# A change to a kernel

A Trainium2 kernel in raw Bass. Each change is traced through the code before it is run; then its result is given, and at the end why.

## The kernel

This version passes the check below.

~~~python
import concourse.bass as bass
from concourse import mybir
from contextlib import ExitStack
def adaln_ffn_kernel(nc, x, cond, w0, b0, w1, b1, w2, b2, weight, bias_k, base_w, router_w, lora_a, lora_b, out):
    f32, f32r = mybir.dt.float32, mybir.dt.float32r
    ALU, ACT, AX = mybir.AluOpType, mybir.ActivationFunctionType, mybir.AxisListType
    B, C, D = x.shape
    P = 128
    PAR = P // C
    NT = B // PAR
    NC = D // P
    K = weight.shape[0]
    E, _, R = lora_a.shape
    ER = E * R
    NW = D + ER + E
    LW = ER + E
    SCALING = 32 / 16
    BANK = 512
    HALF = NC // 2
    XR = 4
    WS = 4
    TOP = 2
    OG = BANK // NT
    x_t = x.rearrange("(t b) c d -> t (b c) d", b=PAR)
    out_t = out.rearrange("(t b) c d -> t (b c) d", b=PAR)
    bias_dram = nc.dram_tensor("bias_rows", [NT, PAR * C], f32)
    ctx = ExitStack()
    with ctx:
        def sb(name, shape, dt=f32):
            return ctx.enter_context(nc.sbuf_tensor(name, shape, dt))
        def sem(name):
            return ctx.enter_context(nc.semaphore(name))
        w_hi = sb("w_hi", [P, NC, NW], f32r)
        w_lo = sb("w_lo", [P, NC, NW], f32r)
        lb_hi = sb("lb_hi", [ER, D], f32r)
        lb_lo = sb("lb_lo", [ER, D], f32r)
        agg = sb("agg", [P, NT, C])
        x_sb = sb("x_sb", [P, XR, D])
        bias_sb = sb("bias_sb", [P, XR, P])
        x_hi = sb("x_hi", [P, 2, D], f32r)
        x_lo = sb("x_lo", [P, 2, D], f32r)
        a_raw = sb("a_raw", [P, XR, P])
        a_hi = sb("a_hi", [P, 2, P], f32r)
        a_lo = sb("a_lo", [P, 2, P], f32r)
        y_sum = sb("y_sum", [P, 2, BANK])
        y_hi = sb("y_hi", [P, 2, D], f32r)
        y_lo = sb("y_lo", [P, 2, D], f32r)
        out_sb = sb("out_sb", [P, 2, D])
        logits = sb("logits", [P, E])
        neg_max = sb("neg_max", [P, 1])
        beats = sb("beats", [P, E, 2 * E])
        ties = sb("ties", [P, E, E])
        earlier = sb("earlier", [P, E, E])
        rank = sb("rank", [P, E])
        chosen = sb("chosen", [P, E])
        exps = sb("exps", [P, E])
        picked = sb("picked", [P, E])
        total = sb("total", [P, 1])
        inv_total = sb("inv_total", [P, 1])
        gate = sb("gate", [P, E])
        mid = sb("mid", [P, ER])
        mid_hi = sb("mid_hi", [ER, P], f32r)
        mid_lo = sb("mid_lo", [ER, P], f32r)
        w_stage = sb("w_stage", [P, WS, D])
        la_raw = sb("la_raw", [P, NC, E, R])
        lb_raw = out_sb[:, 0, :]
        rw_raw = out_sb[0:E, 1, :]
        mixk = sb("mixk", [K, C, C])
        ident = sb("ident", [P, P])
        cond_sb = sb("cond_sb", [P, P])
        cond_t = sb("cond_t", [P, P])
        w0_sb, w1_sb = sb("w0_sb", [P, P]), sb("w1_sb", [P, P])
        w2_sb = sb("w2_sb", [P, K])
        b0_sb, b1_sb = sb("b0_sb", [P, 1]), sb("b1_sb", [P, 1])
        b2_sb = sb("b2_sb", [P, K])
        h1, h2 = sb("h1", [P, P]), sb("h2", [P, P])
        att = sb("att", [P, K])
        att_nm = sb("att_nm", [P, 1])
        att_sum = sb("att_sum", [P, 1])
        att_t = sb("att_t", [K, B])
        bk_sb = sb("bk_sb", [K, C])
        bias_rows = sb("bias_rows_sb", [B, C])
        acc = [[ctx.enter_context(nc.psum_tensor(f"acc{s}{h}", [P, BANK], f32)) for h in range(2)] for s in range(2)]
        side = [ctx.enter_context(nc.psum_tensor(f"side{s}", [P, BANK], f32)) for s in range(2)]
        y_ps = [ctx.enter_context(nc.psum_tensor(f"y_ps{h}", [P, BANK], f32)) for h in range(2)]
        MT = 256
        cond_in, mlp_in, mix_in, rw_in, la_in, lb_in = (sem(n) for n in (
            "cond_in", "mlp_in", "mix_in", "rw_in", "la_in", "lb_in"))
        w_in = [sem(f"w_in{s}") for s in range(WS)]
        zeros_set, consts_set = sem("zeros_set"), sem("consts_set")
        cond_on_pe, cond_t_ready = sem("cond_on_pe"), sem("cond_t_ready")
        mlp_mm, mlp_act, att_step, att_exp = sem("mlp_mm"), sem("mlp_act"), sem("att_step"), sem("att_exp")
        att_tr, att_t_ready, bias_mm, bias_ready, bias_out = (sem(n) for n in (
            "att_tr", "att_t_ready", "bias_mm", "bias_ready", "bias_out"))
        w_tr, w_hi_set, w_lo_set = sem("w_tr"), sem("w_hi_set"), sem("w_lo_set")
        rw_tr, rw_hi_set, rw_lo_set = sem("rw_tr"), sem("rw_hi_set"), sem("rw_lo_set")
        la_hi_set, la_lo_set, lb_hi_set, lb_lo_set = (sem(n) for n in (
            "la_hi_set", "la_lo_set", "lb_hi_set", "lb_lo_set"))
        agg_mm, agg_even, agg_odd = sem("agg_mm"), sem("agg_even"), sem("agg_odd")
        x_in = [sem(f"x_in{s}") for s in range(XR)]
        mix_w_in = [sem(f"mix_w_in{s}") for s in range(XR)]
        MIX_W = 16 * (PAR + 1)
        x_hi_ready, x_lo_ready, a_hi_ready, a_lo_ready = (sem(n) for n in (
            "x_hi_ready", "x_lo_ready", "a_hi_ready", "a_lo_ready"))
        mixed, y_sum_ready, y_hi_ready, y_lo_ready = (sem(n) for n in (
            "mixed", "y_sum_ready", "y_hi_ready", "y_lo_ready"))
        main_done, route_step, exps_ready, mid_tr, mid_hi_ready, mid_lo_ready = (sem(n) for n in (
            "main_done", "route_step", "exps_ready", "mid_tr", "mid_hi_ready", "mid_lo_ready"))
        up_done, out_ready = sem("up_done"), sem("out_ready")
        out_stored = [sem(f"out_stored{s}") for s in range(2)]
        ROUTE = 12
        def from_tile(t, n):
            return t >= n if isinstance(t, int) else True
        def before_tile(t, n):
            return t < n if isinstance(t, int) else True
        def over_tiles(eng, body):
            for t in range(XR):
                body(t, t)
            with eng.Fori(1, NT // XR - 1) as i:
                for k in range(XR):
                    body(i * XR + k, k)
            for t in range(NT - XR, NT):
                body(t, t % XR)
        block = ctx.enter_context(nc.Block())
        @block.sync
        def _(sp):
            sp.dma_start(cond_sb[:, :], cond).then_inc(cond_in, 16)
            sp.dma_start(w0_sb[:, :], w0).then_inc(mlp_in, 16)
            sp.dma_start(w1_sb[:, :], w1).then_inc(mlp_in, 16)
            sp.dma_start(w2_sb[:, :], w2).then_inc(mlp_in, 16)
            sp.dma_start(b0_sb[:, :], b0.rearrange("(p a) -> p a", a=1)).then_inc(mlp_in, 16)
            sp.dma_start(b1_sb[:, :], b1.rearrange("(p a) -> p a", a=1)).then_inc(mlp_in, 16)
            sp.dma_start(b2_sb[:, :], b2.partition_broadcast(P)).then_inc(mlp_in, 16)
            sp.dma_start(mixk[:, :, :], weight.rearrange("k o i a -> k o (i a)")).then_inc(mix_in, 16)
            sp.dma_start(bk_sb[:, :], bias_k).then_inc(mix_in, 16)
            for g in range(D // P):
                if g >= WS:
                    sp.wait_ge(w_tr, 2 * (g - WS + 1))
                sp.dma_start(w_stage[:, g % WS, :], base_w[g * P:(g + 1) * P, :]).then_inc(w_in[g % WS], 16)
            def mixing_weights(t, k):
                for b in range(PAR):
                    part = slice(b * C, (b + 1) * C)
                    sp.dma_start(a_raw[part, k, part], agg[part, t, :]).then_inc(mix_w_in[k], 16)
                sp.dma_start(bias_sb[:, k, :], bias_dram[t, :].partition_broadcast(P)).then_inc(mix_w_in[k], 16)
            def load(t, k):
                sp.wait_ge(out_ready, 2 * (t - XR) + 2)
                sp.dma_start(x_sb[:, k, :], x_t[t, :, :]).then_inc(x_in[k], 16)
                mixing_weights(t, k)
            for k in range(XR):
                sp.dma_start(x_sb[:, k, :], x_t[k, :, :]).then_inc(x_in[k], 16)
            sp.wait_ge(bias_ready, 1)
            sp.dma_start(bias_dram.rearrange("t (b c) -> (t b) c", b=PAR), bias_rows[:, :]).then_inc(bias_out, 16)
            sp.wait_ge(bias_out, 16)
            sp.wait_ge(agg_even, C // OG)
            sp.wait_ge(agg_odd, C // OG)
            sp.wait_ge(zeros_set, 3)
            for k in range(XR):
                mixing_weights(k, k)
            with sp.Fori(1, NT // XR) as i:
                for k in range(XR):
                    load(i * XR + k, k)
        @block.gpsimd
        def _(pool):
            nc.gpsimd.memset(ident[:, :], 0.0).then_inc(zeros_set, 1)
            nc.gpsimd.memset(earlier[:, :, :], 1.0).then_inc(zeros_set, 1)
            nc.gpsimd.memset(a_raw[:, :, :], 0.0).then_inc(zeros_set, 1)
            pool.wait_ge(zeros_set, 3)
            nc.gpsimd.affine_select(out=ident[:, :], in_=ident[:, :], compare_op=ALU.not_equal, fill=1.0,
                                    base=0, pattern=[[-1, P]], channel_multiplier=1).then_inc(consts_set, 1)
            nc.gpsimd.affine_select(out=earlier[:, :, :], in_=earlier[:, :, :], compare_op=ALU.is_gt, fill=0.0,
                                    base=0, pattern=[[1, E], [-1, E]], channel_multiplier=0).then_inc(consts_set, 1)
            pool.wait_ge(la_in, 16 * NC)
            la_v = la_raw[:, :, :, :].rearrange("p c e r -> p c (e r)")
            nc.gpsimd.tensor_copy(w_hi[:, :, D:D + ER], la_v).then_inc(la_hi_set, 1)
            pool.wait_ge(la_hi_set, 1)
            nc.gpsimd.tensor_tensor(w_lo[:, :, D:D + ER], la_v, w_hi[:, :, D:D + ER].bitcast(f32),
                                    ALU.subtract).then_inc(la_lo_set, 1)
            pool.wait_ge(lb_in, 16)
            nc.gpsimd.tensor_copy(lb_hi[:, :], lb_raw[:, :]).then_inc(lb_hi_set, 1)
            pool.wait_ge(lb_hi_set, 1)
            nc.gpsimd.tensor_tensor(lb_lo[:, :], lb_raw[:, :], lb_hi[:, :].bitcast(f32),
                                    ALU.subtract).then_inc(lb_lo_set, 1)
        @block.tensor
        def _(pe):
            def transpose_w(g):
                pe.wait_ge(w_in[g % WS], 16 * (g // WS + 1))
                for h in range(2):
                    if g >= 2:
                        pe.wait_ge(w_lo_set, 2 * (g - 2) + h + 1)
                    for j in range(HALF):
                        c = h * HALF + j
                        last = nc.tensor.transpose(acc[g % 2][h][:, j * P:(j + 1) * P],
                                                   w_stage[:, g % WS, c * P:(c + 1) * P], ident[:, :])
                    last.then_inc(w_tr, 1)
            att_tb = att_t[:, :].rearrange("k (t b) -> k t b", b=PAR)
            def mixing_kernels(n):
                if n >= 2:
                    pe.wait_ge(agg_even, n - 1)
                    pe.wait_ge(agg_odd, n - 1)
                for j in range(OG):
                    for b in range(PAR):
                        last = nc.tensor.matmul(y_ps[n % 2][b * C:(b + 1) * C, j * NT:(j + 1) * NT],
                                                mixk[:, OG * n + j, :], att_tb[:, :, b], start=True, stop=True)
                last.then_inc(agg_mm, 1)
            pe.wait_ge(consts_set, 2)
            pe.wait_ge(cond_in, 16)
            nc.tensor.transpose(side[0][:, 0:P], cond_sb[:, :], ident[:, :]).then_inc(cond_on_pe, 1)
            transpose_w(0)
            pe.wait_ge(cond_t_ready, 1)
            pe.wait_ge(mlp_in, 16 * 6)
            nc.tensor.matmul(side[1][:, 0:P], w0_sb[:, :], cond_t[:, :], start=True, stop=True).then_inc(mlp_mm, 1)
            transpose_w(1)
            pe.wait_ge(mlp_act, 1)
            nc.tensor.matmul(side[0][:, 0:P], w1_sb[:, :], h1[:, :], start=True, stop=True).then_inc(mlp_mm, 1)
            transpose_w(2)
            pe.wait_ge(mlp_act, 2)
            nc.tensor.matmul(side[1][:, 0:K], h2[:, :], w2_sb[:, :], start=True, stop=True).then_inc(mlp_mm, 1)
            transpose_w(3)
            pe.wait_ge(att_step, 4)
            nc.tensor.transpose(side[0][0:K, 0:B], att[:, :], ident[:, :]).then_inc(att_tr, 1)
            pe.wait_ge(rw_in, 16)
            for c in range(NC):
                last = nc.tensor.transpose(side[1][:, c * E:(c + 1) * E], rw_raw[:, c * P:(c + 1) * P],
                                           ident[0:E, 0:E])
            last.then_inc(rw_tr, 1)
            pe.wait_ge(mix_in, 32)
            pe.wait_ge(att_t_ready, 1)
            nc.tensor.matmul(side[0][:, 0:C], att_t[:, :], bk_sb[:, :], start=True, stop=True).then_inc(bias_mm, 1)
            for n in range(C // OG):
                mixing_kernels(n)
                if n % 2 == 1:
                    transpose_w(4 + n // 2)
            def mix_chunk(t, k, c):
                s, h, j = k % 2, c // HALF, c % HALF
                if c == 0:
                    pe.wait_ge(x_hi_ready, t + 1)
                    pe.wait_ge(x_lo_ready, t + 1)
                    pe.wait_ge(a_hi_ready, t + 1)
                    pe.wait_ge(a_lo_ready, t + 1)
                if j == 0:
                    if isinstance(t, int) and t == 0:
                        pe.wait_ge(agg_even, C // OG)
                        pe.wait_ge(agg_odd, C // OG)
                    else:
                        pe.wait_ge(y_sum_ready, 2 * (t - 1) + h + 1)
                cols = slice(c * P, (c + 1) * P)
                o = y_ps[h][:, j * P:(j + 1) * P]
                nc.tensor.matmul(o, x_hi[:, s, cols], a_hi[:, s, :], start=True, stop=False)
                nc.tensor.matmul(o, x_hi[:, s, cols], a_lo[:, s, :], start=False, stop=False)
                last = nc.tensor.matmul(o, x_lo[:, s, cols], a_hi[:, s, :], start=False, stop=True)
                if j == HALF - 1:
                    last.then_inc(mixed, 1)
            def main_chunk(t, k, c):
                s = k % 2
                if c % HALF == 0:
                    pe.wait_ge(y_hi_ready, 2 * t + c // HALF + 1)
                    pe.wait_ge(y_lo_ready, 2 * t + c // HALF + 1)
                if c == 0 and from_tile(t, 2):
                    pe.wait_ge(out_ready, 2 * (t - 2) + 2)
                cols = slice(c * P, (c + 1) * P)
                groups = ((acc[s][0][:, :], slice(0, BANK), False), (acc[s][1][:, :], slice(BANK, 2 * BANK), False),
                          (side[s][:, 0:LW], slice(D, NW), True))
                for y, w, first, final in ((y_hi, w_hi, True, False), (y_hi, w_lo, False, False),
                                           (y_lo, w_hi, False, True)):
                    for o, wc, closes in groups:
                        last = nc.tensor.matmul(o, y[:, s, cols], w[:, c, wc], start=(c == 0 and first),
                                                stop=(closes and c == NC - 1 and final))
                if c == NC - 1:
                    last.then_inc(main_done, 1)
            def transpose_mid(t, k):
                pe.wait_ge(route_step, ROUTE * t + ROUTE)
                nc.tensor.transpose(side[k % 2][:, MT:MT + P], mid[:, :], ident[:, :]).then_inc(mid_tr, 1)
            def up(t, k):
                s = k % 2
                pe.wait_ge(mid_hi_ready, t + 1)
                pe.wait_ge(mid_lo_ready, t + 1)
                for m, w, final in ((mid_hi, lb_hi, False), (mid_hi, lb_lo, False), (mid_lo, lb_hi, True)):
                    for h in range(2):
                        last = nc.tensor.matmul(acc[s][h][:, :], m[:, :], w[:, h * BANK:(h + 1) * BANK],
                                                start=False, stop=final)
                last.then_inc(up_done, 1)
            for c in range(NC):
                mix_chunk(0, 0, c)
            pe.wait_ge(w_hi_set, 2 * NC)
            pe.wait_ge(w_lo_set, 2 * NC)
            pe.wait_ge(rw_hi_set, 1)
            pe.wait_ge(rw_lo_set, 1)
            pe.wait_ge(la_lo_set, 1)
            pe.wait_ge(lb_lo_set, 1)
            def tile(t, k):
                for c in range(NC):
                    main_chunk(t, k, c)
                    if before_tile(t, NT - 1):
                        mix_chunk(t + 1, (k + 1) % XR, c)
                    if c == 2 and from_tile(t, 1):
                        transpose_mid(t - 1, (k - 1) % XR)
                    if c == 4 and from_tile(t, 1):
                        up(t - 1, (k - 1) % XR)
            over_tiles(pe, tile)
            transpose_mid(NT - 1, (NT - 1) % XR)
            up(NT - 1, (NT - 1) % XR)
        @block.scalar
        def _(act):
            act.dma_start(rw_raw[:, :], router_w).then_inc(rw_in, 16)
            for c in range(NC):
                act.dma_start(la_raw[:, c, :, :],
                              lora_a[:, c * P:(c + 1) * P, :].rearrange("e p r -> p e r")).then_inc(la_in, 16)
            act.dma_start(lb_raw[:, :], lora_b.rearrange("e r d -> (e r) d")).then_inc(lb_in, 16)
            def take_w(g):
                for h in range(2):
                    act.wait_ge(w_tr, 2 * g + h + 1)
                    nc.scalar.activation(w_hi[:, h * HALF:(h + 1) * HALF, g * P:(g + 1) * P],
                                         acc[g % 2][h][:, :].rearrange("p (c n) -> p c n", c=HALF),
                                         ACT.Copy).then_inc(w_hi_set, 1)
            take_w(0)
            act.wait_ge(mlp_mm, 1)
            nc.scalar.activation(h1[:, :], side[1][:, 0:P], ACT.Gelu, bias=b0_sb[:, :]).then_inc(mlp_act, 1)
            take_w(1)
            act.wait_ge(mlp_mm, 2)
            nc.scalar.activation(h2[:, :], side[0][:, 0:P], ACT.Gelu, bias=b1_sb[:, :]).then_inc(mlp_act, 1)
            take_w(2)
            act.wait_ge(att_step, 2)
            nc.scalar.activation(exps[:, :], att[:, :], ACT.Exp, bias=att_nm[:, :],
                                 accum_out=att_sum[:, :]).then_inc(att_exp, 1)
            take_w(3)
            for n in range(C // OG):
                act.wait_ge(agg_mm, n + 1)
                nc.scalar.activation(agg[0:C, :, OG * n:OG * n + OG],
                                     y_ps[n % 2][0:C, :].rearrange("p (o t) -> p t o", o=OG),
                                     ACT.Copy).then_inc(agg_even, 1)
                if n % 2 == 1:
                    take_w(4 + n // 2)
            act.wait_ge(rw_tr, 1)
            nc.scalar.activation(w_hi[:, :, D + ER:NW], side[1][:, 0:NC * E].rearrange("p (c e) -> p c e", c=NC),
                                 ACT.Copy).then_inc(rw_hi_set, 1)
            def split_x(t, k):
                act.wait_ge(x_in[k], (t - k) * (16 // XR) + 16)
                if from_tile(t, 2):
                    act.wait_ge(mixed, 2 * (t - 2) + 2)
                nc.scalar.activation(x_hi[:, k % 2, :], x_sb[:, k, :], ACT.Copy).then_inc(x_hi_ready, 1)
                act.wait_ge(mix_w_in[k], (t - k) * (MIX_W // XR) + MIX_W)
                nc.scalar.activation(a_hi[:, k % 2, :], a_raw[:, k, :], ACT.Copy).then_inc(a_hi_ready, 1)
            def split_y(t, k, h):
                act.wait_ge(y_sum_ready, 2 * t + h + 1)
                if from_tile(t, 2):
                    act.wait_ge(main_done, t - 1)
                nc.scalar.activation(y_hi[:, k % 2, h * BANK:(h + 1) * BANK], y_sum[:, h, :],
                                     ACT.Copy).then_inc(y_hi_ready, 1)
            def exponents(t, k):
                act.wait_ge(route_step, ROUTE * t + 2)
                nc.scalar.activation(exps[:, :], logits[:, :], ACT.Exp, bias=neg_max[:, :]).then_inc(exps_ready, 1)
            def split_mid(t, k):
                act.wait_ge(mid_tr, t + 1)
                if from_tile(t, 1):
                    act.wait_ge(up_done, t)
                nc.scalar.activation(mid_hi[:, :], side[k % 2][:, MT:MT + P], ACT.Copy).then_inc(mid_hi_ready, 1)
            split_x(0, 0)
            split_x(1, 1)
            split_y(0, 0, 0)
            def tile(t, k):
                if from_tile(t, 1):
                    exponents(t - 1, (k - 1) % XR)
                split_y(t, k, 1)
                if before_tile(t, NT - 2):
                    split_x(t + 2, (k + 2) % XR)
                if from_tile(t, 1):
                    split_mid(t - 1, (k - 1) % XR)
                if before_tile(t, NT - 1):
                    split_y(t + 1, (k + 1) % XR, 0)
                if from_tile(t, 1):
                    store(t - 1, (k - 1) % XR)
            def store(t, k):
                act.wait_ge(out_ready, 2 * t + 2)
                act.dma_start(out_t[t, :, :], out_sb[:, k % 2, :]).then_inc(out_stored[k % 2], 16)
            over_tiles(act, tile)
            exponents(NT - 1, (NT - 1) % XR)
            split_mid(NT - 1, (NT - 1) % XR)
            store(NT - 1, (NT - 1) % XR)
            for s in range(2):
                act.wait_ge(out_stored[s], 16 * (NT // 2))
        @block.vector
        def _(dve):
            def take_w(g):
                for h in range(2):
                    dve.wait_ge(w_hi_set, 2 * g + h + 1)
                    w = (slice(None), slice(h * HALF, (h + 1) * HALF), slice(g * P, (g + 1) * P))
                    nc.vector.tensor_tensor(w_lo[w], acc[g % 2][h][:, :].rearrange("p (c n) -> p c n", c=HALF),
                                            w_hi[w].bitcast(f32), ALU.subtract).then_inc(w_lo_set, 1)
            dve.wait_ge(cond_on_pe, 1)
            nc.vector.tensor_copy(cond_t[:, :], side[0][:, 0:P]).then_inc(cond_t_ready, 1)
            take_w(0)
            take_w(1)
            take_w(2)
            dve.wait_ge(mlp_mm, 3)
            nc.vector.tensor_tensor(att[:, :], side[1][:, 0:K], b2_sb[:, :], ALU.add).then_inc(att_step, 1)
            dve.wait_ge(att_step, 1)
            nc.vector.tensor_reduce(att_nm[:, :], att[:, :], AX.X, ALU.max, negate=True).then_inc(att_step, 1)
            dve.wait_ge(att_exp, 1)
            nc.vector.reciprocal(att_sum[:, :], att_sum[:, :]).then_inc(att_step, 1)
            dve.wait_ge(att_step, 3)
            nc.vector.tensor_scalar(att[:, :], exps[:, :], att_sum[:, :], None, ALU.mult).then_inc(att_step, 1)
            dve.wait_ge(att_tr, 1)
            nc.vector.tensor_copy(att_t[:, :], side[0][0:K, 0:B]).then_inc(att_t_ready, 1)
            take_w(3)
            dve.wait_ge(bias_mm, 1)
            nc.vector.tensor_copy(bias_rows[:, :], side[0][:, 0:C]).then_inc(bias_ready, 1)
            for n in range(C // OG):
                dve.wait_ge(agg_mm, n + 1)
                nc.vector.tensor_copy(agg[C:P, :, OG * n:OG * n + OG],
                                      y_ps[n % 2][C:P, :].rearrange("p (o t) -> p t o", o=OG)).then_inc(agg_odd, 1)
                if n % 2 == 1:
                    take_w(4 + n // 2)
            dve.wait_ge(rw_hi_set, 1)
            rw = (slice(None), slice(None), slice(D + ER, NW))
            nc.vector.tensor_tensor(w_lo[rw], side[1][:, 0:NC * E].rearrange("p (c e) -> p c e", c=NC),
                                    w_hi[rw].bitcast(f32), ALU.subtract).then_inc(rw_lo_set, 1)
            def split_x(t, k):
                dve.wait_ge(x_hi_ready, t + 1)
                nc.vector.tensor_tensor(x_lo[:, k % 2, :], x_sb[:, k, :], x_hi[:, k % 2, :].bitcast(f32),
                                        ALU.subtract).then_inc(x_lo_ready, 1)
                dve.wait_ge(a_hi_ready, t + 1)
                nc.vector.tensor_tensor(a_lo[:, k % 2, :], a_raw[:, k, :], a_hi[:, k % 2, :].bitcast(f32),
                                        ALU.subtract).then_inc(a_lo_ready, 1)
            def add_bias(t, k, h):
                dve.wait_ge(mixed, 2 * t + h + 1)
                nc.vector.tensor_tensor(y_sum[:, h, :].rearrange("p (c r) -> p c r", c=HALF),
                                        y_ps[h][:, :].rearrange("p (c r) -> p c r", c=HALF),
                                        bias_sb[:, k, :].unsqueeze(1).broadcast_to([P, HALF, P]),
                                        ALU.add).then_inc(y_sum_ready, 1)
            def split_y(t, k, h):
                dve.wait_ge(y_hi_ready, 2 * t + h + 1)
                cols = slice(h * BANK, (h + 1) * BANK)
                nc.vector.tensor_tensor(y_lo[:, k % 2, cols], y_sum[:, h, :], y_hi[:, k % 2, cols].bitcast(f32),
                                        ALU.subtract).then_inc(y_lo_ready, 1)
            def route_logits(t, k):
                dve.wait_ge(main_done, t + 1)
                nc.vector.tensor_copy(logits[:, :], side[k % 2][:, ER:LW]).then_inc(route_step, 1)
                dve.wait_ge(route_step, ROUTE * t + 1)
                nc.vector.tensor_reduce(neg_max[:, :], logits[:, :], AX.X, ALU.max, negate=True).then_inc(route_step, 1)
            def route_choice(t, k):
                other = logits[:, :].unsqueeze(1).broadcast_to([P, E, E])
                own = logits[:, :].unsqueeze(2).broadcast_to([P, E, E])
                nc.vector.tensor_tensor(beats[:, :, 0:E], other, own, ALU.is_gt).then_inc(route_step, 1)
                nc.vector.tensor_tensor(ties[:, :, :], other, own, ALU.is_equal).then_inc(route_step, 1)
                dve.wait_ge(route_step, ROUTE * t + 4)
                nc.vector.tensor_tensor(beats[:, :, E:2 * E], ties[:, :, :], earlier[:, :, :],
                                        ALU.mult).then_inc(route_step, 1)
                dve.wait_ge(route_step, ROUTE * t + 5)
                nc.vector.tensor_reduce(rank[:, :], beats[:, :, :], AX.X, ALU.add).then_inc(route_step, 1)
                dve.wait_ge(route_step, ROUTE * t + 6)
                nc.vector.tensor_scalar(chosen[:, :], rank[:, :], float(TOP), None, ALU.is_lt).then_inc(route_step, 1)
            def route_weigh(t, k):
                dve.wait_ge(route_step, ROUTE * t + 7)
                dve.wait_ge(exps_ready, t + 1)
                nc.vector.tensor_tensor(picked[:, :], exps[:, :], chosen[:, :], ALU.mult).then_inc(route_step, 1)
                dve.wait_ge(route_step, ROUTE * t + 8)
                nc.vector.tensor_reduce(total[:, :], picked[:, :], AX.X, ALU.add).then_inc(route_step, 1)
                dve.wait_ge(route_step, ROUTE * t + 9)
                nc.vector.reciprocal(inv_total[:, :], total[:, :]).then_inc(route_step, 1)
                dve.wait_ge(route_step, ROUTE * t + 10)
                nc.vector.tensor_scalar(gate[:, :], picked[:, :], inv_total[:, :], SCALING,
                                        ALU.mult, ALU.mult).then_inc(route_step, 1)
                dve.wait_ge(route_step, ROUTE * t + 11)
                if from_tile(t, 1):
                    dve.wait_ge(mid_tr, t)
                nc.vector.tensor_tensor(mid[:, :].rearrange("p (e r) -> p e r", e=E),
                                        side[k % 2][:, 0:ER].rearrange("p (e r) -> p e r", e=E),
                                        gate[:, :].unsqueeze(2).broadcast_to([P, E, R]),
                                        ALU.mult).then_inc(route_step, 1)
            def split_mid(t, k):
                dve.wait_ge(mid_hi_ready, t + 1)
                nc.vector.tensor_tensor(mid_lo[:, :], side[k % 2][:, MT:MT + P], mid_hi[:, :].bitcast(f32),
                                        ALU.subtract).then_inc(mid_lo_ready, 1)
            def add_x(t, k):
                dve.wait_ge(up_done, t + 1)
                if from_tile(t, 2):
                    dve.wait_ge(out_stored[k % 2], 8 * (t - k % 2))
                for h in range(2):
                    cols = slice(h * BANK, (h + 1) * BANK)
                    nc.vector.tensor_tensor(out_sb[:, k % 2, cols], acc[k % 2][h][:, :], x_sb[:, k, cols],
                                            ALU.add).then_inc(out_ready, 1)
            split_x(0, 0)
            split_x(1, 1)
            add_bias(0, 0, 0)
            split_y(0, 0, 0)
            def tile(t, k):
                if from_tile(t, 1):
                    route_logits(t - 1, (k - 1) % XR)
                add_bias(t, k, 1)
                if from_tile(t, 1):
                    route_choice(t - 1, (k - 1) % XR)
                    route_weigh(t - 1, (k - 1) % XR)
                split_y(t, k, 1)
                if before_tile(t, NT - 2):
                    split_x(t + 2, (k + 2) % XR)
                if from_tile(t, 1):
                    split_mid(t - 1, (k - 1) % XR)
                if before_tile(t, NT - 1):
                    add_bias(t + 1, (k + 1) % XR, 0)
                    split_y(t + 1, (k + 1) % XR, 0)
                if from_tile(t, 1):
                    add_x(t - 1, (k - 1) % XR)
            over_tiles(dve, tile)
            last = (NT - 1, (NT - 1) % XR)
            route_logits(*last)
            route_choice(*last)
            route_weigh(*last)
            split_mid(*last)
            add_x(*last)
    return nc
_INS = ['x', 'cond_128', 'L0_cond_W0', 'L0_cond_b0', 'L0_cond_W1', 'L0_cond_b1', 'L0_cond_W2', 'L0_cond_b2',
        'L0_cond_weight', 'L0_cond_bias_k', 'L0_ffn_base_W', 'L0_ffn_router_W', 'L0_ffn_lora_A', 'L0_ffn_lora_B']
def kernel(**inputs):
    import numpy as np
    import concourse.bacc as bacc
    from concourse.bass_utils import run_bass_kernel_spmd
    nc = bacc.Bacc("TRN2", target_bir_lowering=False, num_devices=1)
    arrays, args = {}, []
    for name in _INS:
        a = np.ascontiguousarray(inputs[name])
        arrays[f"in_{name}"] = a
        args.append(nc.dram_tensor(f"in_{name}", a.shape, mybir.dt.from_np(a.dtype), kind="ExternalInput").ap())
    shape = inputs['x'].shape
    args.append(nc.dram_tensor("out", shape, mybir.dt.float32, kind="ExternalOutput").ap())
    adaln_ffn_kernel(nc, *args)
    r = run_bass_kernel_spmd(nc, [arrays], core_ids=[0])
    return r.results[0]["out"]
~~~

## The check

Each version is built for the chip and then run in the instruction-level simulator with its race detector on. The run must end, and the outputs must be finite and agree with the reference within bounds. A version can fail by a data race, a semaphore race, a deadlock, NaN or inf, wrong values, a read of memory that it has not written, or a refusal by the build. The simulator fills memory that was never written with NaN and refuses most reads of bytes that still belong to an earlier tile.

## Change 1, to the kernel above

~~~diff
--- before.py
+++ after.py
@@ -13,14 +13,16 @@
     E, _, R = lora_a.shape
     ER = E * R
     NW = D + ER + E
-    LW = ER + E
+    GW = -(-NW // 3 // 4) * 4
+    GROUPS = [(0, GW), (GW, 2 * GW), (2 * GW, NW)]
+    SIDE = D - 2 * GW
     SCALING = 32 / 16
     BANK = 512
     HALF = NC // 2
     XR = 4
-    WS = 4
     TOP = 2
-    OG = BANK // NT
+    OG = BANK // B
+    NA = C // PAR // OG
     x_t = x.rearrange("(t b) c d -> t (b c) d", b=PAR)
     out_t = out.rearrange("(t b) c d -> t (b c) d", b=PAR)
     bias_dram = nc.dram_tensor("bias_rows", [NT, PAR * C], f32)
@@ -37,11 +39,7 @@
         agg = sb("agg", [P, NT, C])
         x_sb = sb("x_sb", [P, XR, D])
         bias_sb = sb("bias_sb", [P, XR, P])
-        x_hi = sb("x_hi", [P, 2, D], f32r)
-        x_lo = sb("x_lo", [P, 2, D], f32r)
-        a_raw = sb("a_raw", [P, XR, P])
-        a_hi = sb("a_hi", [P, 2, P], f32r)
-        a_lo = sb("a_lo", [P, 2, P], f32r)
+        mix_w = sb("mix_w", [P, XR, P])
         y_sum = sb("y_sum", [P, 2, BANK])
         y_hi = sb("y_hi", [P, 2, D], f32r)
         y_lo = sb("y_lo", [P, 2, D], f32r)
@@ -61,8 +59,8 @@
         mid = sb("mid", [P, ER])
         mid_hi = sb("mid_hi", [ER, P], f32r)
         mid_lo = sb("mid_lo", [ER, P], f32r)
-        w_stage = sb("w_stage", [P, WS, D])
-        la_raw = sb("la_raw", [P, NC, E, R])
+        w_stage = sb("w_stage", [P, D // P, D])
+        lmix_w = sb("lmix_w", [P, NC, E, R])
         lb_raw = out_sb[:, 0, :]
         rw_raw = out_sb[0:E, 1, :]
         mixk = sb("mixk", [K, C, C])
@@ -80,13 +78,14 @@
         att_t = sb("att_t", [K, B])
         bk_sb = sb("bk_sb", [K, C])
         bias_rows = sb("bias_rows_sb", [B, C])
-        acc = [[ctx.enter_context(nc.psum_tensor(f"acc{s}{h}", [P, BANK], f32)) for h in range(2)] for s in range(2)]
-        side = [ctx.enter_context(nc.psum_tensor(f"side{s}", [P, BANK], f32)) for s in range(2)]
+        acc = [[ctx.enter_context(nc.psum_tensor(f"acc{s}{h}", [P, BANK], f32)) for h in range(3)] for s in range(2)]
         y_ps = [ctx.enter_context(nc.psum_tensor(f"y_ps{h}", [P, BANK], f32)) for h in range(2)]
-        MT = 256
+        side = [acc[s][2] for s in range(2)]
+        MID = slice(SIDE, SIDE + ER)
+        mid_ps = y_ps[1][:, 0:P]
         cond_in, mlp_in, mix_in, rw_in, la_in, lb_in = (sem(n) for n in (
             "cond_in", "mlp_in", "mix_in", "rw_in", "la_in", "lb_in"))
-        w_in = [sem(f"w_in{s}") for s in range(WS)]
+        w_in = [sem(f"w_in{s}") for s in range(D // P)]
         zeros_set, consts_set = sem("zeros_set"), sem("consts_set")
         cond_on_pe, cond_t_ready = sem("cond_on_pe"), sem("cond_t_ready")
         mlp_mm, mlp_act, att_step, att_exp = sem("mlp_mm"), sem("mlp_act"), sem("att_step"), sem("att_exp")
@@ -96,12 +95,10 @@
         rw_tr, rw_hi_set, rw_lo_set = sem("rw_tr"), sem("rw_hi_set"), sem("rw_lo_set")
         la_hi_set, la_lo_set, lb_hi_set, lb_lo_set = (sem(n) for n in (
             "la_hi_set", "la_lo_set", "lb_hi_set", "lb_lo_set"))
-        agg_mm, agg_even, agg_odd = sem("agg_mm"), sem("agg_even"), sem("agg_odd")
+        agg_mm, agg_act, agg_dve = sem("agg_mm"), sem("agg_act"), sem("agg_dve")
         x_in = [sem(f"x_in{s}") for s in range(XR)]
         mix_w_in = [sem(f"mix_w_in{s}") for s in range(XR)]
         MIX_W = 16 * (PAR + 1)
-        x_hi_ready, x_lo_ready, a_hi_ready, a_lo_ready = (sem(n) for n in (
-            "x_hi_ready", "x_lo_ready", "a_hi_ready", "a_lo_ready"))
         mixed, y_sum_ready, y_hi_ready, y_lo_ready = (sem(n) for n in (
             "mixed", "y_sum_ready", "y_hi_ready", "y_lo_ready"))
         main_done, route_step, exps_ready, mid_tr, mid_hi_ready, mid_lo_ready = (sem(n) for n in (
@@ -121,6 +118,12 @@
                     body(i * XR + k, k)
             for t in range(NT - XR, NT):
                 body(t, t % XR)
+        def take_agg(eng, copy, taken, n, o):
+            eng.wait_ge(agg_mm, n + 1)
+            for b in range(PAR):
+                src = y_ps[n % 2][o * C:(o + 1) * C, :].rearrange("i (j t b) -> i b t j", j=OG, b=PAR)[:, b, :, :]
+                dst = agg[b * C:(b + 1) * C, :, :].rearrange("i t (n j o) -> i n o t j", j=OG, o=PAR)[:, n, o, :, :]
+                copy(dst, src).then_inc(taken, 1)
         block = ctx.enter_context(nc.Block())
         @block.sync
         def _(sp):
@@ -134,16 +137,14 @@
             sp.dma_start(mixk[:, :, :], weight.rearrange("k o i a -> k o (i a)")).then_inc(mix_in, 16)
             sp.dma_start(bk_sb[:, :], bias_k).then_inc(mix_in, 16)
             for g in range(D // P):
-                if g >= WS:
-                    sp.wait_ge(w_tr, 2 * (g - WS + 1))
-                sp.dma_start(w_stage[:, g % WS, :], base_w[g * P:(g + 1) * P, :]).then_inc(w_in[g % WS], 16)
+                sp.dma_start(w_stage[:, g, :], base_w[g * P:(g + 1) * P, :]).then_inc(w_in[g], 16)
             def mixing_weights(t, k):
                 for b in range(PAR):
                     part = slice(b * C, (b + 1) * C)
-                    sp.dma_start(a_raw[part, k, part], agg[part, t, :]).then_inc(mix_w_in[k], 16)
+                    sp.dma_start(mix_w[part, k, part], agg[part, t, :]).then_inc(mix_w_in[k], 16)
                 sp.dma_start(bias_sb[:, k, :], bias_dram[t, :].partition_broadcast(P)).then_inc(mix_w_in[k], 16)
             def load(t, k):
-                sp.wait_ge(out_ready, 2 * (t - XR) + 2)
+                sp.wait_ge(out_ready, 3 * (t - XR) + 3)
                 sp.dma_start(x_sb[:, k, :], x_t[t, :, :]).then_inc(x_in[k], 16)
                 mixing_weights(t, k)
             for k in range(XR):
@@ -151,8 +152,8 @@
             sp.wait_ge(bias_ready, 1)
             sp.dma_start(bias_dram.rearrange("t (b c) -> (t b) c", b=PAR), bias_rows[:, :]).then_inc(bias_out, 16)
             sp.wait_ge(bias_out, 16)
-            sp.wait_ge(agg_even, C // OG)
-            sp.wait_ge(agg_odd, C // OG)
+            sp.wait_ge(agg_act, PAR * NA)
+            sp.wait_ge(agg_dve, PAR * NA)
             sp.wait_ge(zeros_set, 3)
             for k in range(XR):
                 mixing_weights(k, k)
@@ -163,14 +164,14 @@
         def _(pool):
             nc.gpsimd.memset(ident[:, :], 0.0).then_inc(zeros_set, 1)
             nc.gpsimd.memset(earlier[:, :, :], 1.0).then_inc(zeros_set, 1)
-            nc.gpsimd.memset(a_raw[:, :, :], 0.0).then_inc(zeros_set, 1)
+            nc.gpsimd.memset(mix_w[:, :, :], 0.0).then_inc(zeros_set, 1)
             pool.wait_ge(zeros_set, 3)
             nc.gpsimd.affine_select(out=ident[:, :], in_=ident[:, :], compare_op=ALU.not_equal, fill=1.0,
                                     base=0, pattern=[[-1, P]], channel_multiplier=1).then_inc(consts_set, 1)
             nc.gpsimd.affine_select(out=earlier[:, :, :], in_=earlier[:, :, :], compare_op=ALU.is_gt, fill=0.0,
                                     base=0, pattern=[[1, E], [-1, E]], channel_multiplier=0).then_inc(consts_set, 1)
             pool.wait_ge(la_in, 16 * NC)
-            la_v = la_raw[:, :, :, :].rearrange("p c e r -> p c (e r)")
+            la_v = lmix_w[:, :, :, :].rearrange("p c e r -> p c (e r)")
             nc.gpsimd.tensor_copy(w_hi[:, :, D:D + ER], la_v).then_inc(la_hi_set, 1)
             pool.wait_ge(la_hi_set, 1)
             nc.gpsimd.tensor_tensor(w_lo[:, :, D:D + ER], la_v, w_hi[:, :, D:D + ER].bitcast(f32),
@@ -183,24 +184,24 @@
         @block.tensor
         def _(pe):
             def transpose_w(g):
-                pe.wait_ge(w_in[g % WS], 16 * (g // WS + 1))
+                pe.wait_ge(w_in[g], 16)
                 for h in range(2):
                     if g >= 2:
                         pe.wait_ge(w_lo_set, 2 * (g - 2) + h + 1)
                     for j in range(HALF):
                         c = h * HALF + j
                         last = nc.tensor.transpose(acc[g % 2][h][:, j * P:(j + 1) * P],
-                                                   w_stage[:, g % WS, c * P:(c + 1) * P], ident[:, :])
+                                                   w_stage[:, g, c * P:(c + 1) * P], ident[:, :])
                     last.then_inc(w_tr, 1)
-            att_tb = att_t[:, :].rearrange("k (t b) -> k t b", b=PAR)
             def mixing_kernels(n):
                 if n >= 2:
-                    pe.wait_ge(agg_even, n - 1)
-                    pe.wait_ge(agg_odd, n - 1)
+                    pe.wait_ge(agg_act, 2 * (n - 1))
+                    pe.wait_ge(agg_dve, 2 * (n - 1))
                 for j in range(OG):
-                    for b in range(PAR):
-                        last = nc.tensor.matmul(y_ps[n % 2][b * C:(b + 1) * C, j * NT:(j + 1) * NT],
-                                                mixk[:, OG * n + j, :], att_tb[:, :, b], start=True, stop=True)
+                    o = (OG * n + j) * PAR
+                    last = nc.tensor.matmul(y_ps[n % 2][:, j * B:(j + 1) * B],
+                                            mixk[:, o:o + PAR, :].rearrange("k o i -> k (o i)"), att_t[:, :],
+                                            start=True, stop=True)
                 last.then_inc(agg_mm, 1)
             pe.wait_ge(consts_set, 2)
             pe.wait_ge(cond_in, 16)
@@ -226,28 +227,26 @@
             pe.wait_ge(mix_in, 32)
             pe.wait_ge(att_t_ready, 1)
             nc.tensor.matmul(side[0][:, 0:C], att_t[:, :], bk_sb[:, :], start=True, stop=True).then_inc(bias_mm, 1)
-            for n in range(C // OG):
+            for n in range(NA):
                 mixing_kernels(n)
                 if n % 2 == 1:
                     transpose_w(4 + n // 2)
             def mix_chunk(t, k, c):
-                s, h, j = k % 2, c // HALF, c % HALF
+                h, j = c // HALF, c % HALF
                 if c == 0:
-                    pe.wait_ge(x_hi_ready, t + 1)
-                    pe.wait_ge(x_lo_ready, t + 1)
-                    pe.wait_ge(a_hi_ready, t + 1)
-                    pe.wait_ge(a_lo_ready, t + 1)
+                    pe.wait_ge(x_in[k], (t - k) * (16 // XR) + 16)
+                    pe.wait_ge(mix_w_in[k], (t - k) * (MIX_W // XR) + MIX_W)
                 if j == 0:
                     if isinstance(t, int) and t == 0:
-                        pe.wait_ge(agg_even, C // OG)
-                        pe.wait_ge(agg_odd, C // OG)
+                        pe.wait_ge(agg_act, PAR * NA)
+                        pe.wait_ge(agg_dve, PAR * NA)
                     else:
                         pe.wait_ge(y_sum_ready, 2 * (t - 1) + h + 1)
-                cols = slice(c * P, (c + 1) * P)
-                o = y_ps[h][:, j * P:(j + 1) * P]
-                nc.tensor.matmul(o, x_hi[:, s, cols], a_hi[:, s, :], start=True, stop=False)
-                nc.tensor.matmul(o, x_hi[:, s, cols], a_lo[:, s, :], start=False, stop=False)
-                last = nc.tensor.matmul(o, x_lo[:, s, cols], a_hi[:, s, :], start=False, stop=True)
+                    if h == 1 and from_tile(t, 2):
+                        pe.wait_ge(mid_hi_ready, t - 1)
+                        pe.wait_ge(mid_lo_ready, t - 1)
+                last = nc.tensor.matmul(y_ps[h][:, j * P:(j + 1) * P], x_sb[:, k, c * P:(c + 1) * P], mix_w[:, k, :],
+                                        start=True, stop=True)
                 if j == HALF - 1:
                     last.then_inc(mixed, 1)
             def main_chunk(t, k, c):
@@ -256,28 +255,28 @@
                     pe.wait_ge(y_hi_ready, 2 * t + c // HALF + 1)
                     pe.wait_ge(y_lo_ready, 2 * t + c // HALF + 1)
                 if c == 0 and from_tile(t, 2):
-                    pe.wait_ge(out_ready, 2 * (t - 2) + 2)
+                    pe.wait_ge(out_ready, 3 * (t - 2) + 3)
                 cols = slice(c * P, (c + 1) * P)
-                groups = ((acc[s][0][:, :], slice(0, BANK), False), (acc[s][1][:, :], slice(BANK, 2 * BANK), False),
-                          (side[s][:, 0:LW], slice(D, NW), True))
                 for y, w, first, final in ((y_hi, w_hi, True, False), (y_hi, w_lo, False, False),
                                            (y_lo, w_hi, False, True)):
-                    for o, wc, closes in groups:
-                        last = nc.tensor.matmul(o, y[:, s, cols], w[:, c, wc], start=(c == 0 and first),
-                                                stop=(closes and c == NC - 1 and final))
+                    for g, (a, z) in enumerate(GROUPS):
+                        last = nc.tensor.matmul(acc[s][g][:, 0:z - a], y[:, s, cols], w[:, c, a:z],
+                                                start=(c == 0 and first), stop=(c == NC - 1 and final))
                 if c == NC - 1:
                     last.then_inc(main_done, 1)
             def transpose_mid(t, k):
                 pe.wait_ge(route_step, ROUTE * t + ROUTE)
-                nc.tensor.transpose(side[k % 2][:, MT:MT + P], mid[:, :], ident[:, :]).then_inc(mid_tr, 1)
+                pe.wait_ge(y_sum_ready, 2 * min(t + 1, NT - 1) + 2 if isinstance(t, int) else 2 * t + 4)
+                nc.tensor.transpose(mid_ps, mid[:, :], ident[:, :]).then_inc(mid_tr, 1)
             def up(t, k):
                 s = k % 2
                 pe.wait_ge(mid_hi_ready, t + 1)
                 pe.wait_ge(mid_lo_ready, t + 1)
                 for m, w, final in ((mid_hi, lb_hi, False), (mid_hi, lb_lo, False), (mid_lo, lb_hi, True)):
-                    for h in range(2):
-                        last = nc.tensor.matmul(acc[s][h][:, :], m[:, :], w[:, h * BANK:(h + 1) * BANK],
-                                                start=False, stop=final)
+                    for g, (a, z) in enumerate(GROUPS):
+                        z = min(z, D)
+                        last = nc.tensor.matmul(acc[s][g][:, 0:z - a], m[:, :], w[:, a:z], start=False, stop=final,
+                                                skip_group_check=True)
                 last.then_inc(up_done, 1)
             for c in range(NC):
                 mix_chunk(0, 0, c)
@@ -303,7 +302,7 @@
         def _(act):
             act.dma_start(rw_raw[:, :], router_w).then_inc(rw_in, 16)
             for c in range(NC):
-                act.dma_start(la_raw[:, c, :, :],
+                act.dma_start(lmix_w[:, c, :, :],
                               lora_a[:, c * P:(c + 1) * P, :].rearrange("e p r -> p e r")).then_inc(la_in, 16)
             act.dma_start(lb_raw[:, :], lora_b.rearrange("e r d -> (e r) d")).then_inc(lb_in, 16)
             def take_w(g):
@@ -323,23 +322,13 @@
             nc.scalar.activation(exps[:, :], att[:, :], ACT.Exp, bias=att_nm[:, :],
                                  accum_out=att_sum[:, :]).then_inc(att_exp, 1)
             take_w(3)
-            for n in range(C // OG):
-                act.wait_ge(agg_mm, n + 1)
-                nc.scalar.activation(agg[0:C, :, OG * n:OG * n + OG],
-                                     y_ps[n % 2][0:C, :].rearrange("p (o t) -> p t o", o=OG),
-                                     ACT.Copy).then_inc(agg_even, 1)
+            for n in range(NA):
+                take_agg(act, nc.scalar.copy, agg_act, n, 0)
                 if n % 2 == 1:
                     take_w(4 + n // 2)
             act.wait_ge(rw_tr, 1)
             nc.scalar.activation(w_hi[:, :, D + ER:NW], side[1][:, 0:NC * E].rearrange("p (c e) -> p c e", c=NC),
                                  ACT.Copy).then_inc(rw_hi_set, 1)
-            def split_x(t, k):
-                act.wait_ge(x_in[k], (t - k) * (16 // XR) + 16)
-                if from_tile(t, 2):
-                    act.wait_ge(mixed, 2 * (t - 2) + 2)
-                nc.scalar.activation(x_hi[:, k % 2, :], x_sb[:, k, :], ACT.Copy).then_inc(x_hi_ready, 1)
-                act.wait_ge(mix_w_in[k], (t - k) * (MIX_W // XR) + MIX_W)
-                nc.scalar.activation(a_hi[:, k % 2, :], a_raw[:, k, :], ACT.Copy).then_inc(a_hi_ready, 1)
             def split_y(t, k, h):
                 act.wait_ge(y_sum_ready, 2 * t + h + 1)
                 if from_tile(t, 2):
@@ -353,16 +342,12 @@
                 act.wait_ge(mid_tr, t + 1)
                 if from_tile(t, 1):
                     act.wait_ge(up_done, t)
-                nc.scalar.activation(mid_hi[:, :], side[k % 2][:, MT:MT + P], ACT.Copy).then_inc(mid_hi_ready, 1)
-            split_x(0, 0)
-            split_x(1, 1)
+                nc.scalar.activation(mid_hi[:, :], mid_ps, ACT.Copy).then_inc(mid_hi_ready, 1)
             split_y(0, 0, 0)
             def tile(t, k):
                 if from_tile(t, 1):
                     exponents(t - 1, (k - 1) % XR)
                 split_y(t, k, 1)
-                if before_tile(t, NT - 2):
-                    split_x(t + 2, (k + 2) % XR)
                 if from_tile(t, 1):
                     split_mid(t - 1, (k - 1) % XR)
                 if before_tile(t, NT - 1):
@@ -370,7 +355,7 @@
                 if from_tile(t, 1):
                     store(t - 1, (k - 1) % XR)
             def store(t, k):
-                act.wait_ge(out_ready, 2 * t + 2)
+                act.wait_ge(out_ready, 3 * t + 3)
                 act.dma_start(out_t[t, :, :], out_sb[:, k % 2, :]).then_inc(out_stored[k % 2], 16)
             over_tiles(act, tile)
             exponents(NT - 1, (NT - 1) % XR)
@@ -404,24 +389,17 @@
             take_w(3)
             dve.wait_ge(bias_mm, 1)
             nc.vector.tensor_copy(bias_rows[:, :], side[0][:, 0:C]).then_inc(bias_ready, 1)
-            for n in range(C // OG):
-                dve.wait_ge(agg_mm, n + 1)
-                nc.vector.tensor_copy(agg[C:P, :, OG * n:OG * n + OG],
-                                      y_ps[n % 2][C:P, :].rearrange("p (o t) -> p t o", o=OG)).then_inc(agg_odd, 1)
+            for n in range(NA):
+                take_agg(dve, nc.vector.tensor_copy, agg_dve, n, 1)
                 if n % 2 == 1:
                     take_w(4 + n // 2)
             dve.wait_ge(rw_hi_set, 1)
             rw = (slice(None), slice(None), slice(D + ER, NW))
             nc.vector.tensor_tensor(w_lo[rw], side[1][:, 0:NC * E].rearrange("p (c e) -> p c e", c=NC),
                                     w_hi[rw].bitcast(f32), ALU.subtract).then_inc(rw_lo_set, 1)
-            def split_x(t, k):
-                dve.wait_ge(x_hi_ready, t + 1)
-                nc.vector.tensor_tensor(x_lo[:, k % 2, :], x_sb[:, k, :], x_hi[:, k % 2, :].bitcast(f32),
-                                        ALU.subtract).then_inc(x_lo_ready, 1)
-                dve.wait_ge(a_hi_ready, t + 1)
-                nc.vector.tensor_tensor(a_lo[:, k % 2, :], a_raw[:, k, :], a_hi[:, k % 2, :].bitcast(f32),
-                                        ALU.subtract).then_inc(a_lo_ready, 1)
             def add_bias(t, k, h):
+                if h == 0:
+                    dve.wait_ge(mix_w_in[k], (t - k) * (MIX_W // XR) + MIX_W)
                 dve.wait_ge(mixed, 2 * t + h + 1)
                 nc.vector.tensor_tensor(y_sum[:, h, :].rearrange("p (c r) -> p c r", c=HALF),
                                         y_ps[h][:, :].rearrange("p (c r) -> p c r", c=HALF),
@@ -434,7 +412,7 @@
                                         ALU.subtract).then_inc(y_lo_ready, 1)
             def route_logits(t, k):
                 dve.wait_ge(main_done, t + 1)
-                nc.vector.tensor_copy(logits[:, :], side[k % 2][:, ER:LW]).then_inc(route_step, 1)
+                nc.vector.tensor_copy(logits[:, :], side[k % 2][:, SIDE + ER:SIDE + ER + E]).then_inc(route_step, 1)
                 dve.wait_ge(route_step, ROUTE * t + 1)
                 nc.vector.tensor_reduce(neg_max[:, :], logits[:, :], AX.X, ALU.max, negate=True).then_inc(route_step, 1)
             def route_choice(t, k):
@@ -464,23 +442,21 @@
                 if from_tile(t, 1):
                     dve.wait_ge(mid_tr, t)
                 nc.vector.tensor_tensor(mid[:, :].rearrange("p (e r) -> p e r", e=E),
-                                        side[k % 2][:, 0:ER].rearrange("p (e r) -> p e r", e=E),
+                                        side[k % 2][:, MID].rearrange("p (e r) -> p e r", e=E),
                                         gate[:, :].unsqueeze(2).broadcast_to([P, E, R]),
                                         ALU.mult).then_inc(route_step, 1)
             def split_mid(t, k):
                 dve.wait_ge(mid_hi_ready, t + 1)
-                nc.vector.tensor_tensor(mid_lo[:, :], side[k % 2][:, MT:MT + P], mid_hi[:, :].bitcast(f32),
+                nc.vector.tensor_tensor(mid_lo[:, :], mid_ps, mid_hi[:, :].bitcast(f32),
                                         ALU.subtract).then_inc(mid_lo_ready, 1)
             def add_x(t, k):
                 dve.wait_ge(up_done, t + 1)
                 if from_tile(t, 2):
                     dve.wait_ge(out_stored[k % 2], 8 * (t - k % 2))
-                for h in range(2):
-                    cols = slice(h * BANK, (h + 1) * BANK)
-                    nc.vector.tensor_tensor(out_sb[:, k % 2, cols], acc[k % 2][h][:, :], x_sb[:, k, cols],
+                for g, (a, z) in enumerate(GROUPS):
+                    z = min(z, D)
+                    nc.vector.tensor_tensor(out_sb[:, k % 2, a:z], acc[k % 2][g][:, 0:z - a], x_sb[:, k, a:z],
                                             ALU.add).then_inc(out_ready, 1)
-            split_x(0, 0)
-            split_x(1, 1)
             add_bias(0, 0, 0)
             split_y(0, 0, 0)
             def tile(t, k):
@@ -491,8 +467,6 @@
                     route_choice(t - 1, (k - 1) % XR)
                     route_weigh(t - 1, (k - 1) % XR)
                 split_y(t, k, 1)
-                if before_tile(t, NT - 2):
-                    split_x(t + 2, (k + 2) % XR)
                 if from_tile(t, 1):
                     split_mid(t - 1, (k - 1) % XR)
                 if before_tile(t, NT - 1):
~~~

### Trace

1. The hunks in diff order:
 - Constants: `LW` and `WS` go. `GW`, `GROUPS`, `SIDE` and `NA` arrive, and `OG = BANK // B`.
 - SBUF: `x_hi/x_lo/a_hi/a_lo` go, `a_raw` becomes `mix_w`, `la_raw` becomes `lmix_w`, and `w_stage` grows to 8 slots.
 - PSUM: `acc` gets three banks per parity, `side` aliases `acc[s][2]`, and `mid_ps` lies in `y_ps[1]`.
 - Semaphores: eight `w_in`, `agg_act/agg_dve` for `agg_even/agg_odd`, four ready semaphores gone, and the new helper `take_agg`.
 - SP: no `w_tr` wait, `out_ready` counted in threes, and new agg counts.
 - Pool: renames.
 - PE: new `mixing_kernels`, one fp32 matmul per mixing chunk, three groups in `main_chunk` and `up`, and new waits around the mid transpose.
 - ACT and DVE: `split_x` gone, `take_agg` used, `add_bias` waits for `mix_w_in`, and `add_x` has three parts.

2. Shapes. `acc` halves of 4×128 columns fill a 512 bank, so NC=8 and D=1024. Square 128 tiles give B=128, and two blocks per tile give C=64, PAR=2, NT=64. `side[:, MT:MT+P]` feeding `mid_hi [ER, P]` gives ER=128. With E=8, NW=1160, GW=388 and the groups are 388, 388 and 384 columns, each under 512. SIDE=1024-776=248, so the LoRA part is 248:376 and the logits are 376:384, inside the third group. Another small E moves only the end of the last group.

3. Space. PSUM holds 6+2=8 banks of 2 KiB, which is all of it. For SBUF, the removed `x_hi`, `x_lo` are 16384 bytes and `a_hi`, `a_lo` 2048, while `w_stage` adds 16384. The net is 2048 bytes less. A sum of the large buffers: w 74240, lb 8192, agg 16384, x_sb 16384, bias_sb and mix_w 4096, y_sum/y_hi/y_lo 20480, out_sb 8192, w_stage 32768, lmix_w 4096, mixk 16384, making 201216. About 7.5 KB of small buffers bring it near 208.8 thousand, under about 208 KiB (224 less 16 KiB).

4. Does the new `agg` have the same meaning? The matmul uses `mixk[:, o:o+PAR, :]` flattened, so output partition is 64·o'+i, and the moving operand `att_t` has 128 columns 2t+b. Column j·128+2t+b holds output channel (4n+j)·2+o'. `take_agg` reads `"i (j t b) -> i b t j"` at b and writes `"i t (n j o) -> i n o t j"` at n and o, which is channel 8n+2j+o, on partitions 64b+i. This is what `mix_w[part, k, part]` copies. n runs 0..7 and covers 64 channels. ACT and DVE write alternate channels, so their bytes are disjoint. Moving partitions 0:64 to 64:128 is legal through each operand's own start.

5. Banks in that phase. ACT reads partitions 0:64 and DVE 64:128 of the same `y_ps` bank. The Trainium skill (PSUM page) says different quadrants of one bank may be accessed at the same time. Each n adds two increments per engine. For n=2, PE waits for 2, the completion of n=0; for n=7 it waits for 12, the completion of n=5. The end value PAR*NA=16 equals 8·2. `transpose_w(4 + n // 2)` at n=1,3,5,7 still gives g=4..7, and ACT and DVE take them in the same order.

6. Weight staging. Every `w_stage` slot is written once, with its own semaphore waited at 16, so dropping SP's `w_tr` wait leaves no overwrite. `transpose_w` keeps its `w_lo_set` waits for `acc[g % 2][h]`, h below 2, separate from `side`.

7. Who orders PE's new direct reads? `mix_chunk` waits `x_in[k]` for (t-k)·4+16: t=0 gives 16, t=4 gives 32, t=63 with k=3 gives 256. `mix_w_in[k]` is 48 per tile: t=4 gives 96. SP fills `mix_w` after `zeros_set` 3, so the off-diagonal zeros are reached through the same wait. `bias_sb` formerly came to DVE through ACT and PE; `add_bias` now has its own wait at h=0, and h=1 follows on the same queue.

8. Can SP overwrite `x_sb` or `mix_w` while PE reads? `load(t)` waits out_ready 3(t-4)+3. That needs all three parts of `add_x(t-4)`, which waited `up_done`, issued after the mixing of t-4 on PE. The TensorE page of the Trainium skill states that MATMULs complete in program order, so the reads are over. The same chain puts both waiters of `mix_w_in` before its next increments. `add_x` reads `x_sb` after `up_done`, behind PE's wait on `x_in`. For t=4 SP needs 3, supplied by DVE in tile 1.

9. Is `mid_ps` written while `y_ps[1]` is still wanted? Inside `tile(t)`, `y_ps[1]` holds the second half of tile t. `transpose_mid(t-1)` at c=2 waits y_sum_ready 2(t-1)+4=2t+2, which is `add_bias(t, k, 1)`. First trip t=1 needs 4, t=10 needs 22. The final call with T=63 uses min(64,63), so 128, the total count. Then `mix_chunk(t+1, ., 4)` waits `mid_hi_ready` and `mid_lo_ready` at t, both readers of tile t-1. At argument 1 no transpose has happened, and the wait starts correctly at 2.

10. The last tile has no mixing. Its `up(62)` waits for both mid reads at 63 before the final transpose overwrites `mid_ps`. `mid` itself is still guarded by `mid_tr`.

11. Do those waits close a cycle? In tile t, DVE runs route_logits, add_bias(t,1), whose `mixed` 2t+2 came in tile t-1, then routing and split_y. PE passes c=2 once `route_step` is complete. ACT then runs `split_mid(t-1)`, needing mid_tr t and up_done t-1, both behind PE. DVE's `split_mid` follows. Neither needs chunk 4 of mixing. `add_bias(t+1, 0)` needs only chunk 3, already issued, and `split_mid` stands before it in DVE's list. There is no cycle.

12. Accumulation. Each of the three banks gets `start` once, at c=0 on the first pass, and one group only. The main group now stops at c=7, and `up` continues with start=False. By the PSUM page, `last_mm` leaves the bits set, so columns 0:388, 0:388 and 0:248 accumulate onto existing sums. `skip_group_check=True` covers reopening. The third `up` width is min(1160,1024)-776=248, so the logits and LoRA columns stay untouched. `y_ps[1]` has single-matmul groups only, so clearing its bits harms nothing.

13. Bank use around `side`. DVE reads `acc[(t-1)%2][2]` in routing while PE fills `acc[t%2]`. `up(t-1)` waits `mid_lo_ready`, later on DVE than the routing reads. Before reuse, `main_chunk` waits 3(t-2)+3, all three adds. Tiles 0 and 1 reuse setup banks after `rw_lo_set` and `w_lo_set`; the bias copy is earlier on DVE than `rw_lo_set`.

14. Output and leftovers. The `add_x` slices 0:388, 388:776 and 776:1024 cover D, and the store waits 3t+3. No use of `LW`, `MT`, `WS`, `agg_even`, `a_raw` or `split_x` remains, and `lmix_w` is used consistently by ACT and Pool. The mixing operands are both plain fp32, at least as accurate as the former split.

15. No fault was found. The riskiest new access is the mid transpose into `y_ps[1]`, closed by the `y_sum_ready` wait before it and the `mid_hi_ready`/`mid_lo_ready` waits before chunk 4. Next is reopening a stopped group, resting on the written-bits and the skipped check. The forecast is a pass.

Verdict before the run: it passes the check (chance of passing: 88 in 100).

### Result

The version passed the check.

## Why change 1 passed

A near version failed with a data race:

~~~text
PsumBankConflict: PSUM bank conflict (core 0): Activation READ(y_ps0) and the earlier DVE READ(y_ps0) both use PSUM bank 6, partitions 0-31, and nothing orders them: the earlier instruction is DVE instruction #16 and engine Activation is only synchronized with DVE instructions through #12.
Prior Instruction I-2120 : DVE TensorCopy wait:S[agg_mm]>=1 out=[dt.float32@agg_set+262144:[[4096, 64], [64, 64], [2, 4]]] in=[dt.float32@y_ps0_set+1:[[512, 64], [2, 64], [128, 4]]]  update:S[agg_dve]++1
Current Instruction I-1800 : ACT TensorCopy wait:S[agg_mm]>=1 out=[dt.float32@agg_set:[[4096, 64], [64, 64], [2, 4]]] in=[dt.float32@y_ps0_set:[[512, 64], [2, 64], [128, 4]]]  update:S[agg_act]++1
~~~

From that version to this one:

~~~diff
--- before.py
+++ after.py
@@ -119,7 +119,7 @@
             for t in range(NT - XR, NT):
                 body(t, t % XR)
-        def take_agg(eng, copy, taken, n, b):
+        def take_agg(eng, copy, taken, n, o):
             eng.wait_ge(agg_mm, n + 1)
-            for o in range(PAR):
+            for b in range(PAR):
                 src = y_ps[n % 2][o * C:(o + 1) * C, :].rearrange("i (j t b) -> i b t j", j=OG, b=PAR)[:, b, :, :]
                 dst = agg[b * C:(b + 1) * C, :, :].rearrange("i t (n j o) -> i n o t j", j=OG, o=PAR)[:, n, o, :, :]
~~~

The riskiest place is `take_agg`: ACT and DVE wait on the same `agg_mm` value, then both read `y_ps[n % 2]` with nothing ordering them. The passing version fixes `o` per engine: `src = y_ps[n % 2][o * C:(o + 1) * C, :]` gives ACT (o=0) partitions 0-63 and DVE (o=1) partitions 64-127. In the PSUM source the loop over `b` only selects columns (it also selects the partitions of `agg` that are written), so the quadrants read never meet.

The near version fixed `b` and looped over `o`, so each engine read both halves. The message shows the two reads of the lower half (o=0): DVE reads `y_ps0_set+1` (b=1) and ACT `y_ps0_set` (b=0), each over 64 partitions from the first, writing `agg_set+262144` (64·4096, the partitions from 64) and `agg_set`. The bytes differ, but bank 6, partitions 0-31 is shared, and ACT is synchronized with DVE only through #12, not #16.

The deciding rule comes from the Trainium skill's PSUM page and agrees with the message: two engines may not access one bank × 32-partition quadrant at once, reads against reads included, while different quadrants may be accessed together. By that page the near version would risk `PSUM_COLLISION` and wrong reads on a chip; not run.

The mid transpose into `y_ps[1]` is held by its `y_sum_ready` wait and by `mid_hi_ready`/`mid_lo_ready` before chunk 4 of mixing.

The trace in hindsight. The forecast was right. Step 5 decided it: ACT on partitions 0:64 and DVE on 64:128 of one bank, closed by the quadrant rule; the near version breaks exactly that. Step 15 ranked the mid transpose as riskiest and did not mention `take_agg`, though step 5 had closed it. Step 2's E=8 is a guess, since the input shapes are not printed, and step 3's total for the small buffers rests on that and on an unprinted K. The message's `[4096, 64]` and `[2, 4]` confirm NT·C=4096 and OG=4. The pass settles, for the simulator and the build, the space doubt and the reopened accumulation group under `skip_group_check=True`; neither was run on a chip.

To carry over. When two engines share the evacuation of one PSUM bank with no wait between them, check that the fixed index of the split selects partitions in different 32-partition quadrants. Disjoint columns do not suffice, even for two reads.
